# A change to a kernel

A Trainium2 kernel in raw Bass. Each change is traced through the code before it is run; then its result is given, and at the end why.

## The inputs

From the reference program:

~~~python
kernel_name = 'mk_adj_ffn_d2_adj_r2_eb9c73'
~~~

The reference program's inputs, by name, type and shape:

~~~text
x: float32 [4096, 128]
adj: float32 [4096, 4096]
L0_gnn_W: float32 [128, 128]
L0_gnn_b: float32 [128]
L0_ffn_W_in: float32 [128, 644]
L0_ffn_conv_w: float32 [384, 4]
L0_ffn_conv_b: float32 [384]
L0_ffn_dt_bias: float32 [4]
L0_ffn_A_log: float32 [4]
L0_ffn_D: float32 [4]
L0_ffn_norm_w: float32 [256]
L0_ffn_W_out: float32 [256, 128]
L0_ffn_W_lin: float32 [128, 128]
L0_ffn_b_lin: float32 [128]
L1_gnn_x2: float32 [4096, 128]
L1_gnn_eps1: float32 [1]
L1_gnn_eps2: float32 [1]
L1_gnn_W1: float32 [3, 128, 128]
L1_gnn_b1: float32 [3, 128]
L1_gnn_W2: float32 [3, 128, 128]
L1_gnn_b2: float32 [3, 128]
L1_gnn_Wm: float32 [128, 256]
L1_gnn_bm: float32 [128]
L1_ffn_Wr: float32 [128, 8]
L1_ffn_br: float32 [8]
L1_ffn_W1: float32 [8, 128, 128]
L1_ffn_b1: float32 [8, 128]
L1_ffn_g1: float32 [8, 128]
L1_ffn_be1: float32 [8, 128]
L1_ffn_m1: float32 [8, 128]
L1_ffn_v1: float32 [8, 128]
L1_ffn_W2: float32 [8, 128, 128]
L1_ffn_b2: float32 [8, 128]
L1_ffn_g2: float32 [8, 128]
L1_ffn_be2: float32 [8, 128]
L1_ffn_m2: float32 [8, 128]
L1_ffn_v2: float32 [8, 128]
L1_ffn_Wo: float32 [8, 128, 128]
L1_ffn_bo: float32 [8, 128]
~~~

## The kernel

This version passes the check below. Parts that the changes do not touch are left out, as marked.

~~~python
from contextlib import ExitStack
import concourse.bass as bass
from concourse import mybir
ALU = mybir.AluOpType
ACT = mybir.ActivationFunctionType
AX_X = mybir.AxisListType.X
F32 = mybir.dt.float32
F16 = mybir.dt.float16
BF16 = mybir.dt.bfloat16
T = 4096
D = 128
P = 128
NT = T // P
BT = 512
NB = T // BT
C = BT // P
GJ = 2
G = NT // GJ
SLOTS = 8
NBUF = 4
DI, DS, NH, HD = 256, 64, 4, 64
# ... lines 22 to 33 stand in the diff
    ("ident", P), ("barred", P), ("last", P), ("ones", P),
    ("g0_b", D), ("bm", D), ("b_lin", D), ("br", E),
    ("conv_w", 3 * TAPS), ("conv_b", 3), ("skip", 2), ("norm_w", 2), ("eps1", 1), ("eps2", 1),
    ("mlp1_b", 3), ("mlp2_b", 3),
# ... lines 38 to 49 left out
def ts(i, n):
    return bass.ts(i, n)
def wait(eng, sem, value):
    if isinstance(value, int) and value <= 0:
        return
    eng.wait_ge(sem, value)
def build(nc, x_in, x2_in, adj_in, par_in, out):
    with ExitStack() as ctx:
        def sb(name, shape):
            return ctx.enter_context(nc.sbuf_tensor(name, shape, F32))
        def sbt(name, shape, dtype):
            return ctx.enter_context(nc.sbuf_tensor(name, shape, dtype))
        def bank(name):
            return ctx.enter_context(nc.psum_tensor(name, [P, BT], F32))
        def sem(name):
            return ctx.enter_context(nc.semaphore(name))
        par = sb("par", [P, PARAMS])
# ... lines 67 to 72 stand in the diff
        dis = sb("dis", [P, NT])
        stats = sb("stats", [P, C, 6])
# ... lines 75 to 78 left out
        neg_half = sb("neg_half", [P, 2 * E])
        xhat = sb("xhat", [P, C, D])
# ... lines 81 to 88 stand in the diff
        gain = sb("gain", [P, 2])
        hid = [wide[:, i] for i in range(3)]
# ... lines 91 to 102 left out
        dt_row = wide[0:NH, 6]
        da_row = sb("da_row", [NH, BT])
        mid = sbt("mid", [NH, BT], BF16)
        rows = sbt("rows", [P, BT], BF16)
        pick = sbt("pick", [P, NH, P], BF16)
# ... lines 108 to 121 stand in the diff
        ssq = sb("ssq", [P, C])
        msq = sb("msq", [P, C])
        rms = sb("rms", [P, C])
        state = sb("state", [DS, DI])
# ... lines 126 to 132 stand in the diff
            a, b = COL[name]
            return par[0:rows, a + lo:(a + hi if hi is not None else b)]
# ... lines 135 to 143 stand in the diff
        b2, b3, b4, b5, b6, b7 = (bank(f"b{i}_ps") for i in range(2, 8))
        ident = pc("ident")
        par_loaded = sem("par_loaded")
        experts_loaded = sem("experts_loaded")
# ... lines 148 to 163 stand in the diff
        prep_dve = sem("prep_dve")
# ... lines 165 to 171 stand in the diff
                  "x2 x1b st_ps stmul st fhi flo").split()
        p1 = {n: sem("p1_" + n) for n in names1}
        names2 = ("z_sb mlp_ps h mg_ps xm x3 xt_ps xt_sb xt_hi xt_lo gl_ps lg mx sub ex sum rcp gate gt_ps gt_sb gb_ps gb "
                  "w1_ps h1 w2_ps h2 wo_ps acc").split()
        p2 = {n: sem("p2_" + n) for n in names2}
# ... lines 177 to 185 left out
        def counted(ph, b, q, kinds):
            before = sum(NB * sum(k in kinds for k in KINDS[i]) for i in range(ph))
            return before + b * sum(k in kinds for k in KINDS[ph]) + sum(k in kinds for k in KINDS[ph][:q + 1])
        def strip_loaded(ph, b, q):
            return 16 * ((ph * NB + b) * (G // SLOTS) + q // SLOTS + 1)
        def wait_strip_freed(eng, ph, b, q):
            kind = KINDS[ph][q]
            if kind == "F":
# ... lines 194 to 225 stand in the diff
                        wait_strip_freed(sp, ph, b, q - SLOTS)
                    elif not isinstance(b, int) or b > 0:
                        wait_strip_freed(sp, ph, b - 1, q + G - SLOTS)
# ... lines 229 to 239 stand in the diff
                    load(ph, b)
        @block.tensor
        def _(pe):
            def mm(o, l, r, start=True, stop=True, **k):
                return nc.tensor.matmul(o, l, r, start=start, stop=stop, **k)
            def adjacency(ph, b, lo, hi, stationary, halved, free_sem):
                for q in range(lo, hi):
                    if q == 0:
                        wait(pe, free_sem, b)
                    split = KINDS[ph][q] != "F"
                    if split:
                        wait(pe, lo_done[KINDS[ph][q]], counted(ph, b, q, KINDS[ph][q]))
                    else:
                        wait(pe, adj_loaded[q % SLOTS], strip_loaded(ph, b, q))
                    for j in range(GJ):
                        i = q * GJ + j
                        first, last = i == 0, i == NT - 1
# ... lines 257 to 263 stand in the diff
                    ins.then_inc(split_used if split else adj_used, 1)
            def transposes(src, dst, n, done):
# ... lines 266 to 322 stand in the diff
            pe.wait_ge(prep_pool, 8)
            def chunk_scores(a, c):
# ... lines 325 to 332 left out
                nc.tensor.transpose(b4[:, DI:DI + DS], bs[:, cc], pc("ident", 0, DS, rows=DS)).then_inc(p1["xT_ps"], 1)
# ... lines 334 to 338 left out
                for h in range(NH):
                    mm(b5[:, h * P:(h + 1) * P], pick[:, h, :], rows[:, cc], start=False, stop=False, skip_group_check=True)
                    ins = mm(b5[:, h * P:(h + 1) * P], rows[:, cc], unpick[:, h, :], start=False, stop=(h == NH - 1),
# ... lines 342 to 345 left out
            def chunk_outputs(a, c):
# ... lines 347 to 360 left out
                for h in range(NH):
                    ins = mm(b6[:, h * HD:(h + 1) * HD], decay[i][:, h, :], xdt[i][:, h * HD:(h + 1) * HD],
# ... lines 363 to 378 left out
            def iter1(b, here, before):
# ... lines 380 to 398 left out
                if before:
# ... lines 400 to 409 left out
                    for c in range(C):
                        bk = (b6, b7)[c // 2]
                        ins = mm(bk[:, c % 2 * DI:(c % 2 + 1) * DI], xhat_t[:, c * P:(c + 1) * P], pc("w_in", 0, DI))
# ... lines 413 to 415 left out
                if before:
# ... lines 417 to 419 left out
                    for k, src in enumerate((acum, dt_row[:])):
                        for c in range(C):
                            ins = nc.tensor.transpose(b5[:, (k * C + c) * NH:(k * C + c + 1) * NH],
# ... lines 423 to 430 left out
                for step in range(C + 3):
                    if before:
# ... lines 433 to 437 left out
                            chunk_turn(a, step - 2)
                        if step < C:
# ... lines 440 to 446 stand in the diff
            iter1(NB, False, True)
            pe.wait_ge(p1["flo"], NB)
            pe.wait_ge(p1["x2"], C * NB)
# ... lines 450 to 465 left out
            def expert_out(a, e):
# ... lines 467 to 469 left out
                for c in range(C):
                    ins = mm(b7[:, c * D:(c + 1) * D], h2[e % 2][:, c * P:(c + 1) * P], pc("ewo", e * D, (e + 1) * D))
                ins.then_inc(p2["wo_ps"], 1)
            def iter2(b, here, before):
# ... lines 474 to 481 left out
                if before:
# ... lines 483 to 489 left out
                    for c in range(C):
                        ins = mm(b3[:, c * D:(c + 1) * D], hid[2][:, c * P:(c + 1) * P], pc("wm", 0, D))
# ... lines 492 to 498 left out
                    for c in range(C):
                        ins = mm(b3[:, c * E:(c + 1) * E], xhat_t[:, c * P:(c + 1) * P], pc("wr"))
                    ins.then_inc(p2["gl_ps"], 1)
                    fill(1)
                    for e in range(E + 2):
# ... lines 504 to 507 left out
                        if e == 2:
                            wait(pe, p2["gate"], b)
                            for c in range(C):
                                ins = nc.tensor.transpose(b3[0:E, c * P:(c + 1) * P], gate[:, c, :], ident)
                            ins.then_inc(p2["gt_ps"], 1)
                        if e == 3:
                            wait(pe, p2["gt_sb"], b)
                            for c in range(C):
                                ins = mm(b3[:, c * D:(c + 1) * D], gate_t[:, c * P:(c + 1) * P], pc("bo", rows=E))
# ... lines 517 to 526 left out
            with pe.Fori(2, NB) as b:
                iter2(b, True, True)
            iter2(NB, False, True)
        @block.scalar
        def _(act):
# ... lines 532 to 584 stand in the diff
                A(feat16[:, ts(a, C), 0, :], fresh[:], ACT.Copy).then_inc(p1["fhi"], 1)
            def iter1(b, here, upcoming):
# ... lines 587 to 589 left out
                wait(act, split_used, block_done(1, a))
                wait(act, p1["zt_ps"], a)
                if isinstance(b, int) and b == 1:
                    wait(act, p0["mlp_ps"], 3 * NB)
                A(z_t[:], acc_ps[:], ACT.Copy).then_inc(p1["z_sb"], 1)
# ... lines 595 to 636 left out
                for step in range(C + 2):
# ... lines 638 to 648 left out
                    if step >= 2:
# ... lines 650 to 653 left out
                        A(y_t[i][:], y2[i][:], ACT.Square, accum_out=ssq[:, c:c + 1]).then_inc(p1["ssq"], 1)
                        wait(act, p1["yT_ps"], n + 1)
                        wait(act, p1["ssq"], n + 1)
                        A(y_t[i][:], b7[:, 0:DI], ACT.Copy).then_inc(p1["yT"], 1)
                    hi(min(at[step] + 2, G), min(at[step + 1] + 2, G))
                    if step == C:
# ... lines 660 to 667 stand in the diff
                iter1(b, (1, b), (1, b + 1))
            iter1(NB - 1, (1, NB - 1), (2, 0))
            iter1(NB, (2, 0), (2, 1))
            next_halves(NB - 1)
            def iter2(b, here, upcoming):
# ... lines 673 to 676 left out
                wait(act, split_used, block_done(2, a))
                wait(act, p2["mlp_ps"], 3 * a)
# ... lines 679 to 715 left out
        def _(dve):
            V = nc.vector
            def norm_stats(n, tile):
                norm_sums(n, tile)
                norm_aggregate(n)
# ... lines 721 to 725 left out
            def norm_aggregate(n):
                wait(dve, ln_norm, 4 * n)
# ... lines 728 to 731 left out
            def norm_apply(n, tile, dst):
                wait(dve, ln_rstd, n + 1)
                for c in range(C):
# ... lines 735 to 755 stand in the diff
                    V.tensor_scalar(skip_d[:, k, :], ident, pc("skip", k, k + 1), None, ALU.mult).then_inc(prep_dve, 1)
                dve.wait_ge(prep_pe, 1)
                for k in range(2):
                    V.tensor_scalar(w_ol[:, k, :], b6[:, k * P:(k + 1) * P], pc("norm_w", k, k + 1), None, ALU.mult).then_inc(prep_dve, 1)
                V.memset(rows[:], 0.0).then_inc(rows_set, 1)
                V.tensor_copy(pick[:], pc("pick").unsqueeze(2).broadcast_to([P, NH, P])).then_inc(rows_set, 1)
                V.tensor_scalar(unpick[:], pc("pick").unsqueeze(2).broadcast_to([P, NH, P]), -1.0, None, ALU.mult).then_inc(rows_set, 1)
                V.tensor_copy(ident16[:], ident).then_inc(rows_set, 1)
                V.tensor_copy(barred[:], pc("barred")).then_inc(rows_set, 1)
            def rows4(ap):
# ... lines 766 to 819 stand in the diff
                wait(dve, ln_norm, 4 * (NB + 2 * a + 2))
                wait(dve, p1["fhi"], a + 1)
                V.tensor_tensor(feat16[:, ts(a, C), 1, :], fresh[:], feat16[:, ts(a, C), 0, :], ALU.subtract).then_inc(p1["flo"], 1)
            def iter1(b, here, upcoming):
# ... lines 824 to 828 left out
                if late:
                    wait(dve, p1["x2"], C * a)
# ... lines 831 to 870 left out
                            V.tensor_tensor_scan(acum[:, cc], pc("ones", rows=NH), da_row[:, cc], 0.0, ALU.mult, ALU.add).then_inc(p1["scan"], 1)
# ... lines 872 to 899 left out
                for step in range(C + 3):
# ... lines 901 to 915 left out
                    if step < C:
# ... lines 917 to 919 left out
                        V.tensor_tensor(decay[i][:], decay[i][:], b2[:, 0:P].unsqueeze(1).broadcast_to([P, NH, P]), ALU.mult).then_inc(p1["m"], 1)
                    if step == C + 2:
                        make_lo(dve, "V", *upcoming, 0, 2)
                    if step >= 3:
# ... lines 924 to 927 left out
                        V.scalar_tensor_tensor(out=x[:, t0 + c, :], in0=tr_ps[:, 0:D], scalar=rms[:, c:c + 1], in1=x[:, t0 + c, :],
                                               op0=ALU.mult, op1=ALU.add).then_inc(p1["x2"], 1)
                    if step == 1:
# ... lines 931 to 938 stand in the diff
            iter1(NB - 1, (1, NB - 1), (2, 0))
            iter1(NB, (2, 0), (2, 1))
            n = 3 * NB - 1
            dve.wait_ge(p1["x2"], C * NB)
# ... lines 943 to 1007 left out
        def _(pool):
            Q = nc.gpsimd
            def norm_rstd(n):
                wait(pool, ln_aggr, 4 * n + 4)
                wait(pool, ln_rstd, n)
                hold(Q)
                Q.tensor_scalar(var[:], mv[:, :, 1], LN_EPS, None, ALU.add).then_inc(ln_var, 1)
                wait(pool, ln_var, n + 1)
                Q.tensor_tensor(rstd[:], var[:], neg_half[:, 0:C], ALU.pow).then_inc(ln_rstd, 1)
# ... lines 1017 to 1035 left out
            def degrees(a):
                wait(pool, p0["deg"], a + 1)
                d = p0["dis"]
                hold(Q)
                Q.tensor_scalar(dg[:, 0, :], deg[:], 0.0, None, ALU.is_equal).then_inc(d, 1)
                wait(pool, d, 5 * a + 1)
                Q.tensor_tensor(dg[:, 1, :], deg[:], dg[:, 0, :], ALU.add).then_inc(d, 1)
                Q.tensor_scalar(dg[:, 3, :], dg[:, 0, :], -1.0, 1.0, ALU.mult, ALU.add).then_inc(d, 1)
                wait(pool, d, 5 * a + 3)
                Q.tensor_tensor(dg[:, 2, :], dg[:, 1, :], neg_half[:, 0:C], ALU.pow).then_inc(d, 1)
                wait(pool, d, 5 * a + 4)
                Q.tensor_tensor(dis[:, ts(a, C)], dg[:, 2, :], dg[:, 3, :], ALU.mult).then_inc(d, 1)
            def own_share(a):
                tb = ts(a, C)
                wait(pool, p0["s32"], 4 * a + 4)
                wait(pool, p0["sx"], 2 * a)
                hold(Q)
                Q.tensor_tensor(decay[1][:], fresh[:], dis[:, tb].unsqueeze(2).broadcast_to([P, C, D]), ALU.mult).then_inc(p0["sx"], 1)
# ... lines 1054 to 1079 stand in the diff
                    norm_rstd(NB + 2 * a - 1)
                norm_rstd(NB + 2 * a)
                make_lo(pool, "Q", *here, LEAD, 8)
                tb = ts(a, C)
                wait(pool, ln_norm, 4 * (NB + 2 * a + 1))
                hold(Q)
                Q.tensor_tensor(x[:, tb, :], x[:, tb, :], pc("b_lin").unsqueeze(1).broadcast_to([P, C, D]), ALU.add).then_inc(p1["x1b"], 1)
                make_lo(pool, "Q", *here, 8, 12)
                for step in range(C + 2):
# ... lines 1089 to 1108 left out
                    if step >= 2:
# ... lines 1110 to 1113 left out
                        Q.tensor_scalar(msq[:, c:c + 1], ssq[:, c:c + 1], 1.0 / DI, RMS_EPS, ALU.mult, ALU.add).then_inc(p1["rv"], 1)
                        wait(pool, p1["rv"], n + 1)
                        wait(pool, p1["x2"], C * a)
# ... lines 1117 to 1124 stand in the diff
            iter1(NB - 1, (1, NB - 1), (2, 0))
            iter1(NB, (2, 0), None)
            norm_rstd(3 * NB - 1)
            make_lo(pool, "Q", 2, 0, 12, G)
# ... lines 1129 to 1152 left out
def kernel(**inputs):
# ... lines 1154 to 1167 left out
    for part in range(3):
# ... lines 1169 to 1191 left out
    put("mlp2_w", v["L1_gnn_W2"].transpose(2, 0, 1).reshape(D, 3 * D))
    put("wm", v["L1_gnn_Wm"].reshape(D, 2, D).transpose(2, 1, 0).reshape(D, 2 * D))
    put("wr", v["L1_ffn_Wr"])
    put("ew1", v["L1_ffn_W1"].transpose(1, 0, 2).reshape(D, E * D))
# ... lines 1196 to 1202 stand in the diff
    args = [nc.dram_tensor(n, a.shape, mybir.dt.from_np(a.dtype), kind="ExternalInput").ap() for n, a in arrays.items()]
    res = nc.dram_tensor("out_dram", (NB, P, C, D), F32, kind="ExternalOutput").ap()
# ... lines 1205 to 1207 left out
~~~

## The check

Each version is built for the chip and then run in the instruction-level simulator with its race detector on. The run must end, and the outputs must be finite and agree with the reference within bounds. A version can fail by a data race, a semaphore race, a deadlock, NaN or inf, wrong values, a read of memory that it has not written, or a refusal by the build. The simulator fills memory that was never written with NaN and refuses most reads of bytes that still belong to an earlier tile.

## Change 1, to the kernel above

~~~diff
--- before.py
+++ after.py
@@ -22,12 +22,12 @@
 TAPS = 4
 E = 8
 LN_EPS, RMS_EPS, BN_EPS = 1e-5, 1e-5, 1e-3
-KINDS = ["FQ" * 8, "FVFQFQFQFQFVFVFV", "VVQVVVQVQVQVVVQV"]
+KINDS = ["V" * 16, "FVFQFQFQFQFVFVFV", "VVQVVVQVQVQVVVQV"]
 CHUNK_FILL = (1, 0, 1, 1, 1, 1, 0)
 EXPERT_FILL = (0, 1, 1, 0, 1, 0, 1, 1, 1, 0)
-SUMS = G // 2
 EARLY = G - 2
 LEAD = 4
+NBUF0, LEAD0 = 8, 6
 SPLITS = [sum(k != "F" for k in kinds) for kinds in KINDS]
 assert all(n % NBUF == 0 for n in SPLITS) and all(k[-1] != "F" for k in KINDS)
 _WIDTHS = [
@@ -67,6 +67,7 @@
         ring = sb("ring", [P, SLOTS, GJ, BT])
         x = sb("x", [P, NT, D])
         halves = sbt("halves", [P, NBUF, 2, GJ, BT], F16)
+        union = sb("union", [P, 4, GJ * BT])
         sup = sb("sup", [P, NT, D])
         feat = sb("feat", [P, NT, D])
         side = sb("side", [P, NT, D])
@@ -81,8 +82,12 @@
         xhat_t = sb("xhat_t", [P, BT])
         z_t = sb("z_t", [P, BT])
         xt16 = sbt("xt16", [P, 2, BT], F16)
-        work = sb("work", [P, 7, BT])
-        part, pair, colsum = [work[:, 2 * k:2 * k + 2] for k in range(2)], work[:, 4:6], work[:, 6]
+        work = union[:, 0:3].rearrange("p a (b t) -> p (a b) t", b=2)
+        spans = union[:, 3]
+        halves0 = union[:].bitcast(F16).rearrange("p n (k j t) -> p n k j t", k=2, j=GJ)
+        colsum = sb("colsum", [P, BT])
+        ones16 = sbt("ones16", [P, 32], F16)
+        share = sb("share", [P, 1])
         wide = sb("wide", [P, 7, BT])
         deg = sb("deg", [P, C])
         dg = sb("dg", [P, 4, C])
@@ -108,14 +113,14 @@
         unpick = sbt("unpick", [P, NH, P], BF16)
         ident16 = sbt("ident16", [P, P], BF16)
         barred = sbt("barred", [P, P], BF16)
-        acum = work[0:NH, 6]
+        acum = colsum[0:NH, :]
         cols = sb("cols", [P, 2, C, NH])
         dec = sb("dec", [P, 3, C * NH])
         dece = sb("dece", [P, 3, C * NH])
         decay = [sb(f"decay{i}", [P, NH, P]) for i in range(2)]
         xt = [sb(f"xt{i}", [P, DI + DS]) for i in range(2)]
-        xdt = [sb(f"xdt{i}", [P, DI]) for i in range(2)]
-        xdd = [sb(f"xdd{i}", [P, DI]) for i in range(2)]
+        xdt = [spans[:, i * DI:(i + 1) * DI] for i in range(2)]
+        xdd = [spans[:, (2 + i) * DI:(3 + i) * DI] for i in range(2)]
         y = [sb(f"y{i}", [P, DI]) for i in range(2)]
         y2 = [sb(f"y2{i}", [P, DI]) for i in range(2)]
         y_t = [sb(f"y_t{i}", [P, DI]) for i in range(2)]
@@ -126,7 +131,7 @@
         lg = sb("lg", [P, 3, C, E])
         red = sb("red", [P, 3, C])
         gate = sb("gate", [P, C, E])
-        gate_t = work[0:E, 6]
+        gate_t = colsum[0:E, :]
         h1 = [wide[:, 3 + i] for i in range(2)]
         h2 = [wide[:, 5 + i] for i in range(2)]
         def pc(name, lo=0, hi=None, rows=P):
@@ -135,9 +140,9 @@
         def as_halves(t):
             return t[:].bitcast(F16).rearrange("p t (k d) -> p t k d", k=2)
         sup16, feat16 = as_halves(sup), as_halves(feat)
+        x2_stage = side
         ew1_stage = side[:, NT - E:, :]
         ew1_16 = pc("ew1").bitcast(F16).rearrange("p (e k d) -> p e k d", e=E, k=2)
-        x2_stage = wide[:, 0:4].rearrange("p a (b j d) -> p (a b) j d", b=2, j=GJ)
         fresh = decay[0]
         acc_ps = bank("acc_ps")
         tr_ps = bank("tr_ps")
@@ -148,16 +153,15 @@
         ew1_split = sem("ew1_split")
         x_loaded = sem("x_loaded")
         x_rest_loaded = sem("x_rest_loaded")
-        x2_loaded = sem("x2_loaded")
-        x2_odd_loaded = sem("x2_odd_loaded")
-        x2_split = sem("x2_split")
+        x2_loaded = [sem(f"x2_loaded{k}") for k in range(4)]
+        x2_hi = sem("x2_hi")
+        x2_lo = sem("x2_lo")
         rows_set = sem("rows_set")
         adj_loaded = [sem(f"adj_loaded{q}") for q in range(SLOTS)]
         adj_used = sem("adj_used")
         split_used = sem("split_used")
         hi_done = sem("hi_done")
         lo_done = {"V": sem("lo_done_v"), "Q": sem("lo_done_q")}
-        adj_summed = sem("adj_summed")
         out_stored = sem("out_stored")
         consts_set = sem("consts_set")
         prep_pe = sem("prep_pe")
@@ -165,7 +169,7 @@
         prep_act = sem("prep_act")
         prep_pool = sem("prep_pool")
         ln_stats, ln_aggr, ln_var, ln_rstd, ln_norm = (sem(n) for n in ("ln_stats", "ln_aggr", "ln_var", "ln_rstd", "ln_norm"))
-        names0 = "xt_ps deg_ps sup_ps mlp_ps mg_ps z_sb xt_sb h part colsum sup deg mg dis s32 shi slo sx sf".split()
+        names0 = "acc xt_ps deg_ps sup_ps mlp_ps mg_ps z_sb xt_sb h colsum sup deg mg dis s32 shi slo sx sf".split()
         p0 = {n: sem("p0_" + n) for n in names0}
         names1 = ("z_sb zt_ps x1 xt_ps xt_sb proj_ps zp_ps xbc dtact dtexp dtln dtrow scan zs conv carry act cols_ps cols "
                   "end_ps dec dece xT_ps xT rb_ps ee gt_ps m rest mid rows xdt xdd y_ps y0 y y2 ssq rv rms yT_ps yT o_ps "
@@ -194,32 +198,33 @@
                 wait(eng, adj_used, counted(ph, b, q, "F"))
             else:
                 wait(eng, lo_done[kind], counted(ph, b, q, kind))
-            if ph == 0:
-                wait(eng, adj_summed, G // 2 * b + q // 2 + 1)
         def block_done(ph, b):
             return counted(ph, b, G - 1, "VQ")
         def buffer(ph, q):
-            return (counted(ph, 0, q, "VQ") - 1) % NBUF
+            n = counted(ph, 0, q, "VQ") - 1
+            if ph == 0:
+                n = n % NBUF0
+                return halves[:, n] if n < NBUF else halves0[:, n - NBUF]
+            return halves[:, n % NBUF]
         def make_hi(act, ph, b, lo, hi):
             for q in range(lo, hi):
                 if KINDS[ph][q] == "F":
                     continue
                 wait(act, adj_loaded[q % SLOTS], strip_loaded(ph, b, q))
-                wait(act, split_used, counted(ph, b, q, "VQ") - NBUF)
-                nc.scalar.activation(halves[:, buffer(ph, q), 0], ring[:, q % SLOTS], ACT.Copy).then_inc(hi_done, 1)
+                wait(act, split_used, counted(ph, b, q, "VQ") - (NBUF0 if ph == 0 else NBUF))
+                nc.scalar.activation(buffer(ph, q)[:, 0], ring[:, q % SLOTS], ACT.Copy).then_inc(hi_done, 1)
         def make_lo(eng, kind, ph, b, lo, hi):
             for q in range(lo, hi):
                 if KINDS[ph][q] != kind:
                     continue
                 wait(eng, adj_loaded[q % SLOTS], strip_loaded(ph, b, q))
                 wait(eng, hi_done, counted(ph, b, q, "VQ"))
-                eng.tensor_tensor(halves[:, buffer(ph, q), 1], ring[:, q % SLOTS], halves[:, buffer(ph, q), 0],
+                eng.tensor_tensor(buffer(ph, q)[:, 1], ring[:, q % SLOTS], buffer(ph, q)[:, 0],
                                   ALU.subtract).then_inc(lo_done[kind], 1)
         block = ctx.enter_context(nc.Block())
         @block.sync
         def _(sp):
-            featv = feat[:].rearrange("p (s e j) d -> p s e j d", e=2, j=GJ)
-            stagev = x2_stage
+            chunk = NT // 4
             def load(ph, b):
                 for q in range(G):
                     if q >= SLOTS:
@@ -229,11 +234,10 @@
                     elif ph > 0:
                         wait_strip_freed(sp, ph - 1, NB - 1, q + G - SLOTS)
                     sp.dma_start(ring[:, q % SLOTS], adj_in[b, q]).then_inc(adj_loaded[q % SLOTS], 16)
-                    if ph == 0 and isinstance(b, int) and q == 0:
-                        for j in range(GJ):
-                            sp.dma_start(featv[:, :, 0, j], x2_in[0, j]).then_inc(x2_loaded, 16)
-            for j in range(GJ):
-                sp.dma_start(stagev[:, :, j], x2_in[1, j]).then_inc(x2_odd_loaded, 16)
+                    if ph == 0 and isinstance(b, int) and b == 0 and q in (1, 3, 5):
+                        k = (q + 1) // 2
+                        sp.dma_start(x2_stage[:, ts(k, chunk), :], x2_in[:, ts(k, chunk), :]).then_inc(x2_loaded[k], 16)
+            sp.dma_start(x2_stage[:, 0:chunk, :], x2_in[:, 0:chunk, :]).then_inc(x2_loaded[0], 16)
             for ph in range(3):
                 load(ph, 0)
                 with sp.Fori(1, NB) as b:
@@ -257,7 +261,7 @@
                         if not split:
                             ins = mm(acc_ps[:], stationary[:, i, :], ring[:, q % SLOTS, j, :], start=first, stop=last)
                             continue
-                        hi_lo = halves[:, buffer(ph, q)]
+                        hi_lo = buffer(ph, q)
                         mm(acc_ps[:], halved[:, i, 0, :], hi_lo[:, 0, j, :], start=first, stop=False)
                         mm(acc_ps[:], halved[:, i, 0, :], hi_lo[:, 1, j, :], start=False, stop=False)
                         ins = mm(acc_ps[:], halved[:, i, 1, :], hi_lo[:, 0, j, :], start=False, stop=last)
@@ -266,57 +270,104 @@
                 for c in range(n):
                     ins = nc.tensor.transpose(dst[:, c * P:(c + 1) * P], src(c), ident)
                 ins.then_inc(done, 1)
-            def iter0(b, here, before):
-                if before:
-                    wait(pe, p0["colsum"], SUMS * b)
-                    wait(pe, p0["deg"], b - 1)
-                    for c in range(C):
-                        ins = mm(b5[:, c:c + 1], colsum[:, c * P:(c + 1) * P], pc("ones", 0, 1))
-                    ins.then_inc(p0["deg_ps"], 1)
-                if here:
-                    adjacency(0, b, 0, 1, feat, feat16, p0["z_sb"])
-                    if isinstance(b, int) and b == 0:
-                        pe.wait_ge(x2_split, 4)
-                    adjacency(0, b, 1, 4, feat, feat16, None)
-                    if isinstance(b, int) and b == 0:
-                        pe.wait_ge(par_loaded, 16)
-                    wait(pe, ln_norm, 4 * (b + 1))
-                    transposes(lambda c: xhat[:, c, :], tr_ps, C, p0["xt_ps"])
-                for l in range(3):
-                    if before:
-                        if l == 0:
-                            wait(pe, p0["z_sb"], b)
-                            wait(pe, p0["h"], 3 * (b - 1))
+            def strips0(b, q0):
+                for q in (q0, q0 + 1):
+                    if q == 0:
+                        wait(pe, p0["z_sb"], b)
+                    wait(pe, lo_done["V"], counted(0, b, q, "V"))
+                    hi_lo = buffer(0, q)
+                    for j in range(GJ):
+                        i = q * GJ + j
+                        mm(acc_ps[:], feat16[:, i, 0, :], hi_lo[:, 0, j, :], start=i == 0, stop=False)
+                        mm(acc_ps[:], feat16[:, i, 0, :], hi_lo[:, 1, j, :], start=False, stop=False)
+                        ins = mm(acc_ps[:], feat16[:, i, 1, :], hi_lo[:, 0, j, :], start=False, stop=i == NT - 1)
+                    if q == G - 1:
+                        ins.then_inc(p0["acc"], 1)
+                if q0 == 0:
+                    wait(pe, p0["colsum"], b)
+                for q in (q0, q0 + 1):
+                    hi_lo = buffer(0, q)
+                    for g in range(2 * GJ):
+                        ins = mm(b7[32 * g:32 * (g + 1), :], ones16[:], hi_lo[:, g % 2, g // 2, :],
+                                 start=q == 0, stop=q == G - 1, tile_position=(0, 32 * g))
+                ins.then_inc(split_used, 2)
+            def degrees(a):
+                wait(pe, p0["colsum"], a + 1)
+                wait(pe, p0["deg"], a)
+                for c in range(C):
+                    ins = mm(b5[:, c:c + 1], colsum[:, c * P:(c + 1) * P], share[:])
+                ins.then_inc(p0["deg_ps"], 1)
+            def turn(b):
+                wait(pe, ln_norm, 4 * (b + 1))
+                wait(pe, p0["xt_sb"], b)
+                transposes(lambda c: xhat[:, c, :], tr_ps, C, p0["xt_ps"])
+            def support(b):
+                wait(pe, p0["xt_sb"], b + 1)
+                wait(pe, p0["sup"], b)
+                for c in range(C):
+                    ins = mm(b3[:, c * D:(c + 1) * D], xhat_t[:, c * P:(c + 1) * P], pc("g0_w"))
+                ins.then_inc(p0["sup_ps"], 1)
+            def mlp(a, l):
+                if l == 0:
+                    wait(pe, p0["z_sb"], a + 1)
+                wait(pe, p0["h"], 3 * a + l)
+                mm(b2[:], pc("mlp2_w", l * D, (l + 1) * D), z_t[:] if l == 0 else hid[l - 1][:]).then_inc(p0["mlp_ps"], 1)
+            def merge(a):
+                wait(pe, p0["h"], 3 * a + 3)
+                wait(pe, p0["mg"], a)
+                for c in range(C):
+                    ins = mm(b4[:, c * D:(c + 1) * D], hid[2][:, c * P:(c + 1) * P], pc("wm", D, 2 * D))
+                ins.then_inc(p0["mg_ps"], 1)
+            def iter0(b, before, follows):
+                first = isinstance(b, int) and b == 0
+                for k in range(G // 2):
+                    if first and k % 2 == 0:
+                        pe.wait_ge(x2_lo, k // 2 + 1)
+                    strips0(b, 2 * k)
+                    if k == 0:
+                        if before:
+                            degrees(b - 1)
+                            mlp(b - 1, 0)
+                    if k == 1:
+                        if first:
+                            pe.wait_ge(par_loaded, 16)
+                            turn(0)
                         else:
-                            wait(pe, p0["h"], 3 * (b - 1) + l)
-                        mm(b2[:], pc("mlp2_w", l * D, (l + 1) * D), z_t[:] if l == 0 else hid[l - 1][:]).then_inc(p0["mlp_ps"], 1)
-                    if here:
-                        adjacency(0, b, 4 * l + 4, 4 * l + (8 if l < 2 else 6), feat, feat16, None)
-                    if here and l == 0:
-                        wait(pe, p0["xt_sb"], b + 1)
-                        wait(pe, p0["sup"], b)
-                        for c in range(C):
-                            ins = mm(b3[:, c * D:(c + 1) * D], xhat_t[:, c * P:(c + 1) * P], pc("g0_w"))
-                        ins.then_inc(p0["sup_ps"], 1)
-                if before:
-                    wait(pe, p0["h"], 3 * b)
-                    wait(pe, p0["mg"], b - 1)
-                    for c in range(C):
-                        ins = mm(b4[:, c * D:(c + 1) * D], hid[2][:, c * P:(c + 1) * P], pc("wm", D, 2 * D))
-                    ins.then_inc(p0["mg_ps"], 1)
-                if here:
-                    adjacency(0, b, 14, 16, feat, feat16, None)
-            pe.wait_ge(x2_loaded, 32)
-            iter0(0, True, False)
+                            support(b)
+                    if k == 2:
+                        if first:
+                            support(0)
+                        if before:
+                            mlp(b - 1, 1)
+                    if k == 4 and before:
+                        mlp(b - 1, 2)
+                    if k == 6 and before:
+                        merge(b - 1)
+                if follows:
+                    turn(b + 1)
+            pe.wait_ge(consts_set, 4)
+            iter0(0, False, True)
             for k in range(2):
                 ins = mm(b6[:, k * P:(k + 1) * P], pc("w_out_t", k * P, (k + 1) * P), pc("w_lin"))
             ins.then_inc(prep_pe, 1)
-            iter0(1, True, True)
-            with pe.Fori(2, NB) as b:
+            with pe.Fori(1, NB - 1) as b:
                 iter0(b, True, True)
-            iter0(NB, False, True)
+            iter0(NB - 1, True, False)
+            pe.wait_ge(p0["z_sb"], NB)
+            pe.wait_ge(p0["sf"], NB - 1)
+            pe.wait_ge(p0["slo"], NB - 1)
+            adjacency(1, 0, 0, 2, sup, sup16, None)
+            degrees(NB - 1)
+            mlp(NB - 1, 0)
+            adjacency(1, 0, 2, 6, sup, sup16, None)
+            mlp(NB - 1, 1)
+            adjacency(1, 0, 6, 10, sup, sup16, None)
+            mlp(NB - 1, 2)
+            adjacency(1, 0, 10, 14, sup, sup16, None)
+            merge(NB - 1)
             pe.wait_ge(p0["sf"], NB)
             pe.wait_ge(p0["slo"], NB)
+            adjacency(1, 0, 14, G, sup, sup16, None)
             pe.wait_ge(p0["mg"], NB)
             pe.wait_ge(rows_set, 5)
             pe.wait_ge(prep_dve, 7)
@@ -440,7 +491,6 @@
                             chunk_scores(a, step)
                     fill(at, at + CHUNK_FILL[step])
                     at += CHUNK_FILL[step]
-            iter1(0, True, False)
             iter1(1, True, True)
             with pe.Fori(2, NB) as b:
                 iter1(b, True, True)
@@ -532,53 +582,75 @@
             A = nc.scalar.activation
             ew = COL["ew1"][0]
             act.dma_start(x[:, 0:C, :], x_in[:, 0:C, :]).then_inc(x_loaded, 16)
-            act.wait_ge(x2_loaded, 32)
+            def split_x2(k):
+                act.wait_ge(x2_loaded[k], 16)
+                A(feat16[:, ts(k, NT // 4), 0, :], x2_stage[:, ts(k, NT // 4), :], ACT.Copy).then_inc(x2_hi, 1)
+            split_x2(0)
             act.dma_start(par[:, 0:ew], par_in[:, 0:ew]).then_inc(par_loaded, 16)
             act.dma_start(x[:, C:, :], x_in[:, C:, :]).then_inc(x_rest_loaded, 16)
-            make_hi(act, 0, 0, 0, LEAD)
+            make_hi(act, 0, 0, 0, 2)
+            split_x2(1)
+            make_hi(act, 0, 0, 2, 4)
+            split_x2(2)
+            make_hi(act, 0, 0, 4, 6)
+            split_x2(3)
             act.wait_ge(par_loaded, 16)
             A(a_neg[:, 0:1], pc("a_log", rows=NH), ACT.Exp).then_inc(prep_act, 1)
-            def iter0(b, here, before, upcoming):
-                if before:
-                    if isinstance(b, int) and b == 1:
-                        act.wait_ge(prep_dve, 2)
-                    wait(act, split_used, block_done(0, b - 1))
-                    wait(act, p0["mlp_ps"], 3 * (b - 1))
-                    A(z_t[:], acc_ps[:], ACT.Identity, scale=gain[:, 1:2]).then_inc(p0["z_sb"], 1)
-                if here:
-                    make_hi(act, 0, b, LEAD, 6)
-                    wait(act, p0["xt_ps"], b + 1)
-                    wait(act, p0["sup_ps"], b)
-                    A(xhat_t[:], tr_ps[:], ACT.Copy).then_inc(p0["xt_sb"], 1)
-                    make_hi(act, 0, b, 6, 8)
-                for l in range(3):
-                    if before:
-                        wait(act, p0["mlp_ps"], 3 * (b - 1) + l + 1)
-                        if l == 2:
-                            wait(act, p0["mg_ps"], b - 1)
-                        A(hid[l][:], b2[:], ACT.Relu, bias=pc("mlp2_b", l, l + 1)).then_inc(p0["h"], 1)
-                    if here and l < 2:
-                        make_hi(act, 0, b, 4 * l + 4 + LEAD, 4 * l + 8 + LEAD)
-                if before:
-                    a = b - 1
-                    wait(act, p0["dis"], 5 * a + 5)
-                    wait(act, p0["sx"], 2 * a)
-                    wait(act, p0["slo"], a)
-                    for c in range(C):
-                        A(fresh[:, c, :], sup[:, 4 * a + c, :], ACT.Copy, scale=dis[:, ts(4 * a + c, 1)]).then_inc(p0["s32"], 1)
-                    wait(act, p0["s32"], 4 * a + 4)
-                    A(sup[:, ts(2 * a, GJ), :], fresh[:, 0:GJ, :], ACT.Copy).then_inc(p0["sf"], 1)
-                    A(sup16[:, ts(2 * a + 1, GJ), 0, :], fresh[:, GJ:, :], ACT.Copy).then_inc(p0["shi"], 1)
-                if upcoming:
-                    make_hi(act, *upcoming, 0, LEAD)
-            iter0(0, True, False, (0, 1))
+            def mean(a):
+                wait(act, p0["acc"], a + 1)
+                wait(act, p0["mlp_ps"], 3 * a)
+                A(z_t[:], acc_ps[:], ACT.Identity, scale=gain[:, 1:2]).then_inc(p0["z_sb"], 1)
+            def turned(b):
+                wait(act, p0["xt_ps"], b + 1)
+                wait(act, p0["sup_ps"], b)
+                A(xhat_t[:], tr_ps[:], ACT.Copy).then_inc(p0["xt_sb"], 1)
+            def layer(a, l):
+                wait(act, p0["mlp_ps"], 3 * a + l + 1)
+                if l == 2:
+                    wait(act, p0["mg_ps"], a)
+                A(hid[l][:], b2[:], ACT.Relu, bias=pc("mlp2_b", l, l + 1)).then_inc(p0["h"], 1)
+            def support(a):
+                wait(act, p0["dis"], 5 * a + 5)
+                wait(act, p0["sx"], 2 * a)
+                wait(act, p0["slo"], a)
+                for c in range(C):
+                    A(fresh[:, c, :], sup[:, 4 * a + c, :], ACT.Copy, scale=dis[:, ts(4 * a + c, 1)]).then_inc(p0["s32"], 1)
+                wait(act, p0["s32"], 4 * a + 4)
+                A(sup[:, ts(2 * a, GJ), :], fresh[:, 0:GJ, :], ACT.Copy).then_inc(p0["sf"], 1)
+                A(sup16[:, ts(2 * a + 1, GJ), 0, :], fresh[:, GJ:, :], ACT.Copy).then_inc(p0["shi"], 1)
+            make_hi(act, 0, 0, LEAD0, 8)
+            turned(0)
+            make_hi(act, 0, 0, 8, G)
+            make_hi(act, 0, 1, 0, LEAD0)
+            act.wait_ge(x2_lo, 4)
             act.dma_start(ew1_stage, par_in[:, ew:ew + E * D].rearrange("p (e d) -> p e d", e=E)).then_inc(experts_loaded, 16)
             act.dma_start(par[:, ew + E * D:], par_in[:, ew + E * D:]).then_inc(experts_loaded, 16)
-            iter0(1, True, True, (0, 2))
-            with act.Fori(2, NB - 1) as b:
-                iter0(b, True, True, (0, b + 1))
-            iter0(NB - 1, True, True, (1, 0))
-            iter0(NB, False, True, None)
+            def iter0(b):
+                mean(b - 1)
+                turned(b)
+                make_hi(act, 0, b, LEAD0, 8)
+                layer(b - 1, 0)
+                make_hi(act, 0, b, 8, 12)
+                layer(b - 1, 1)
+                make_hi(act, 0, b, 12, 14)
+                support(b - 1)
+                make_hi(act, 0, b, 14, G)
+                layer(b - 1, 2)
+            act.wait_ge(prep_dve, 2)
+            with act.Fori(1, NB - 1) as b:
+                iter0(b)
+                make_hi(act, 0, b + 1, 0, LEAD0)
+            iter0(NB - 1)
+            make_hi(act, 1, 0, 0, LEAD)
+            mean(NB - 1)
+            layer(NB - 1, 0)
+            make_hi(act, 1, 0, LEAD, 8)
+            support(NB - 1)
+            layer(NB - 1, 1)
+            make_hi(act, 1, 0, 8, 12)
+            layer(NB - 1, 2)
+            make_hi(act, 1, 0, 12, G)
+            make_hi(act, 1, 1, 0, LEAD)
             at = [sum(CHUNK_FILL[:k]) + 11 for k in range(C + 3)]
             def next_halves(a):
                 wait(act, ln_norm, 4 * (NB + 2 * a + 2))
@@ -660,8 +732,6 @@
                         make_hi(act, *upcoming, 0, 2)
                 if here != (2, 0):
                     make_hi(act, *upcoming, 2, LEAD)
-            make_hi(act, 1, 0, LEAD, G)
-            make_hi(act, 1, 1, 0, LEAD)
             act.wait_ge(p1["carry"], 3)
             iter1(1, (1, 1), (1, 2))
             with act.Fori(2, NB - 1) as b:
@@ -735,21 +805,24 @@
                     V.tensor_scalar(dst(c), tile(c), mv[:, c, 0:1], rstd[:, c:c + 1], ALU.subtract, ALU.mult).then_inc(ln_norm, 1)
             V.memset(neg_half[:], -0.5).then_inc(consts_set, 1)
             V.memset(state[:], 0.0).then_inc(consts_set, 1)
-            dve.wait_ge(consts_set, 2)
-            dve.wait_ge(x2_odd_loaded, 32)
-            odd = feat16.rearrange("p (s e j) k d -> p s e j k d", e=2, j=GJ)[:, :, 1]
-            for j in range(GJ):
-                V.tensor_copy(odd[:, :, j, 0], x2_stage[:, :, j]).then_inc(x2_split, 1)
-            dve.wait_ge(x2_split, 2)
-            for j in range(GJ):
-                V.tensor_tensor(odd[:, :, j, 1], x2_stage[:, :, j], odd[:, :, j, 0], ALU.subtract).then_inc(x2_split, 1)
+            V.memset(ones16[:], 1.0).then_inc(consts_set, 1)
+            V.memset(share[:], 1.0 / 32).then_inc(consts_set, 1)
+            dve.wait_ge(consts_set, 4)
+            def split_x2(k):
+                dve.wait_ge(x2_hi, k + 1)
+                t = ts(k, NT // 4)
+                V.tensor_tensor(feat16[:, t, 1, :], x2_stage[:, t, :], feat16[:, t, 0, :], ALU.subtract).then_inc(x2_lo, 1)
+            split_x2(0)
+            make_lo(dve, "V", 0, 0, 0, 2)
+            split_x2(1)
             dve.wait_ge(x_loaded, 16)
             norm_stats(0, lambda c: x[:, c, :])
             norm_apply(0, lambda c: x[:, c, :], lambda c: xhat[:, c, :])
-            def prepare():
+            def prepare_gain():
                 dve.wait_ge(par_loaded, 16)
                 V.tensor_scalar(gain[:, 0:1], pc("eps1"), 1.0, 1.0, ALU.add, ALU.add).then_inc(prep_dve, 1)
                 V.tensor_scalar(gain[:, 1:2], pc("eps2"), 1.0, 1.0, ALU.add, ALU.add).then_inc(prep_dve, 1)
+            def prepare():
                 dve.wait_ge(prep_act, 1)
                 V.tensor_scalar(a_neg[:, 1:2], a_neg[:, 0:1], -1.0, None, ALU.mult).then_inc(prep_dve, 1)
                 for k in range(2):
@@ -766,54 +839,82 @@
                 return ap[:].rearrange("p (c d) -> p c d", c=C)
             def bias4(name):
                 return pc(name).unsqueeze(1).broadcast_to([P, C, D])
-            def iter0(b, here, before, follows):
-                if before:
-                    wait(dve, p0["deg_ps"], b)
-                    wait(dve, p0["dis"], 5 * (b - 1))
-                    V.tensor_scalar(deg[:], b5[:, 0:C], 1.0, None, ALU.add).then_inc(p0["deg"], 1)
-                if here:
-                    for k in range(G // 2):
-                        for q in (2 * k, 2 * k + 1):
-                            wait(dve, adj_loaded[q % SLOTS], strip_loaded(0, b, q))
-                        dst = part[k % 2] if k else pair
-                        wait(dve, p0["colsum"], SUMS * b + max(k - 2, 0))
-                        s0 = 2 * k % SLOTS
-                        V.tensor_tensor(dst, ring[:, s0], ring[:, s0 + 1], ALU.add).then_inc(adj_summed, 1)
-                        if k:
-                            wait(dve, adj_summed, G // 2 * b + k + 1)
-                            wait(dve, p0["colsum"], SUMS * b + k - 1)
-                            V.tensor_tensor(pair, pair, part[k % 2], ALU.add).then_inc(p0["colsum"], 1)
-                        if k == 1 and follows:
-                            if isinstance(b, int) and b == 0:
-                                dve.wait_ge(x_rest_loaded, 16)
-                            norm_stats(b + 1, lambda c: x[:, 4 * (b + 1) + c, :])
-                        if k == 4:
-                            wait(dve, p0["sup_ps"], b + 1)
-                            V.tensor_tensor(sup[:, ts(b, C), :], rows4(b3), bias4("g0_b"), ALU.add).then_inc(p0["sup"], 1)
-                        if k == 6 and follows:
-                            wait(dve, p0["xt_ps"], b + 1)
-                            norm_apply(b + 1, lambda c: x[:, 4 * (b + 1) + c, :], lambda c: xhat[:, c, :])
-                    wait(dve, p0["colsum"], SUMS * b + SUMS - 1)
-                    wait(dve, p0["deg_ps"], b)
-                    V.tensor_tensor(colsum, pair[:, 0], pair[:, 1], ALU.add).then_inc(p0["colsum"], 1)
-                if before:
-                    a = b - 1
-                    wait(dve, p0["mg_ps"], b)
-                    V.tensor_tensor(side[:, ts(a, C), :], rows4(b4), bias4("bm"), ALU.add).then_inc(p0["mg"], 1)
-                    wait(dve, p0["shi"], b)
-                    odd = ts(2 * a + 1, GJ)
-                    V.tensor_tensor(sup16[:, odd, 1, :], fresh[:, GJ:, :], sup16[:, odd, 0, :], ALU.subtract).then_inc(p0["slo"], 1)
-            iter0(0, True, False, True)
+            def row_sums(a):
+                wait(dve, split_used, block_done(0, a))
+                wait(dve, p0["deg_ps"], a)
+                V.tensor_copy(colsum[:], b7[:]).then_inc(p0["colsum"], 1)
+            def degree(a):
+                wait(dve, p0["deg_ps"], a + 1)
+                wait(dve, p0["dis"], 5 * a)
+                V.tensor_scalar(deg[:], b5[:, 0:C], 1.0, None, ALU.add).then_inc(p0["deg"], 1)
+            def support(b):
+                wait(dve, p0["sup_ps"], b + 1)
+                V.tensor_tensor(sup[:, ts(b, C), :], rows4(b3), bias4("g0_b"), ALU.add).then_inc(p0["sup"], 1)
+            def merged(a):
+                wait(dve, p0["mg_ps"], a + 1)
+                V.tensor_tensor(side[:, ts(a, C), :], rows4(b4), bias4("bm"), ALU.add).then_inc(p0["mg"], 1)
+            def support_lo(a):
+                wait(dve, p0["shi"], a + 1)
+                odd = ts(2 * a + 1, GJ)
+                V.tensor_tensor(sup16[:, odd, 1, :], fresh[:, GJ:, :], sup16[:, odd, 0, :], ALU.subtract).then_inc(p0["slo"], 1)
+            def next_stats(b):
+                norm_stats(b, lambda c: x[:, 4 * b + c, :])
+            def next_apply(b):
+                wait(dve, p0["xt_ps"], b)
+                norm_apply(b, lambda c: x[:, 4 * b + c, :], lambda c: xhat[:, c, :])
+            make_lo(dve, "V", 0, 0, 2, 4)
+            split_x2(2)
+            make_lo(dve, "V", 0, 0, 4, 6)
+            split_x2(3)
+            make_lo(dve, "V", 0, 0, 6, 8)
+            prepare_gain()
+            dve.wait_ge(x_rest_loaded, 16)
+            next_stats(1)
+            make_lo(dve, "V", 0, 0, 8, 10)
+            support(0)
+            make_lo(dve, "V", 0, 0, 10, 14)
+            next_apply(1)
+            make_lo(dve, "V", 0, 0, 14, G)
+            make_lo(dve, "V", 0, 1, 0, LEAD0)
+            def iter0(b, follows):
+                row_sums(b - 1)
+                make_lo(dve, "V", 0, b, LEAD0, 8)
+                degree(b - 1)
+                make_lo(dve, "V", 0, b, 8, 10)
+                if follows:
+                    next_stats(b + 1)
+                support(b)
+                make_lo(dve, "V", 0, b, 10, 13)
+                if follows:
+                    next_apply(b + 1)
+                make_lo(dve, "V", 0, b, 13, 15)
+                support_lo(b - 1)
+                make_lo(dve, "V", 0, b, 15, G)
+            iter0(1, True)
+            make_lo(dve, "V", 0, 2, 0, LEAD0 - 2)
+            merged(0)
+            make_lo(dve, "V", 0, 2, LEAD0 - 2, LEAD0)
             prepare()
-            iter0(1, True, True, True)
             dve.wait_ge(experts_loaded, 32)
             V.tensor_copy(ew1_16[:, :, 0], ew1_stage).then_inc(ew1_split, 1)
             dve.wait_ge(ew1_split, 1)
             V.tensor_tensor(ew1_16[:, :, 1], ew1_stage, ew1_16[:, :, 0], ALU.subtract).then_inc(ew1_split, 1)
             with dve.Fori(2, NB - 1) as b:
-                iter0(b, True, True, True)
-            iter0(NB - 1, True, True, False)
-            iter0(NB, False, True, False)
+                iter0(b, True)
+                make_lo(dve, "V", 0, b + 1, 0, LEAD0 - 2)
+                merged(b - 1)
+                make_lo(dve, "V", 0, b + 1, LEAD0 - 2, LEAD0)
+            iter0(NB - 1, False)
+            make_lo(dve, "V", 1, 0, 0, LEAD)
+            merged(NB - 2)
+            row_sums(NB - 1)
+            degree(NB - 1)
+            make_lo(dve, "V", 1, 0, LEAD, 10)
+            support_lo(NB - 1)
+            make_lo(dve, "V", 1, 0, 10, 12)
+            merged(NB - 1)
+            make_lo(dve, "V", 1, 0, 12, G)
+            make_lo(dve, "V", 1, 1, 0, 2)
             for k in range(3):
                 V.memset(xbc[k][:, 0:TAPS - 1], 0.0).then_inc(p1["carry"], 1)
             def next_halves(a):
@@ -931,8 +1032,6 @@
                         lo(12, 14)
                     if step == 3:
                         lo(14, G)
-            make_lo(dve, "V", 1, 0, 0, G)
-            make_lo(dve, "V", 1, 1, 0, 2)
             iter1(1, (1, 1), (1, 2))
             with dve.Fori(2, NB - 1) as b:
                 iter1(b, (1, b), (1, b + 1))
@@ -1054,26 +1153,22 @@
                 wait(pool, p0["sx"], 2 * a + 1)
                 hold(Q)
                 Q.tensor_tensor(x[:, tb, :], x[:, tb, :], decay[1][:], ALU.add).then_inc(p0["sx"], 1)
-            def iter0(b, before, upcoming, norm):
-                if before:
-                    degrees(b - 1)
-                make_lo(pool, "Q", 0, b, LEAD, 8)
-                if norm:
-                    norm_rstd(b + 1)
-                make_lo(pool, "Q", 0, b, 8, G)
-                if before:
-                    own_share(b - 1)
-                if upcoming:
-                    make_lo(pool, "Q", *upcoming, 0, LEAD)
-            make_lo(pool, "Q", 0, 0, 0, LEAD)
-            iter0(0, False, (0, 1), True)
+            norm_rstd(1)
             batch_norm()
-            iter0(1, True, (0, 2), True)
-            with pool.Fori(2, NB - 1) as b:
-                iter0(b, True, (0, b + 1), True)
-            iter0(NB - 1, True, None, False)
+            def iter0(b):
+                degrees(b - 1)
+                norm_rstd(b + 1)
+                own_share(b - 1)
+            with pool.Fori(1, NB - 1) as b:
+                iter0(b)
+            degrees(NB - 2)
+            own_share(NB - 2)
+            make_lo(pool, "Q", 1, 0, 0, LEAD)
             degrees(NB - 1)
+            make_lo(pool, "Q", 1, 0, LEAD, 6)
             own_share(NB - 1)
+            make_lo(pool, "Q", 1, 0, 6, G)
+            make_lo(pool, "Q", 1, 1, 0, LEAD)
             def iter1(b, here, upcoming):
                 a = b - 1
                 if not isinstance(b, int) or b > 1:
@@ -1117,8 +1212,6 @@
                         Q.tensor_tensor(rms[:, c:c + 1], msq[:, c:c + 1], neg_half[:, 0:1], ALU.pow).then_inc(p1["rms"], 1)
                 if upcoming:
                     make_lo(pool, "Q", *upcoming, 0, LEAD)
-            make_lo(pool, "Q", 1, 0, 0, G)
-            make_lo(pool, "Q", 1, 1, 0, LEAD)
             iter1(1, (1, 1), (1, 2))
             with pool.Fori(2, NB - 1) as b:
                 iter1(b, (1, b), (1, b + 1))
@@ -1196,7 +1289,7 @@
     put("ew2", v["L1_ffn_W2"].transpose(1, 0, 2).reshape(D, E * D))
     put("ewo", v["L1_ffn_Wo"].transpose(1, 0, 2).reshape(D, E * D))
     x = np.ascontiguousarray(v["x"].reshape(NT, P, D).transpose(1, 0, 2))
-    x2 = np.ascontiguousarray(v["L1_gnn_x2"].reshape(G // 2, 2, GJ, P, D).transpose(1, 2, 3, 0, 4))
+    x2 = np.ascontiguousarray(v["L1_gnn_x2"].reshape(NT, P, D).transpose(1, 0, 2))
     arrays = {"x_dram": x, "x2_dram": x2,
               "adj_dram": adj, "par_dram": par}
     nc = bacc.Bacc("TRN2", target_bir_lowering=False, num_devices=1)
~~~

### Trace

**Step 1. The diff, hunk by hunk.**
- Constants: `KINDS[0]` becomes sixteen "V"; `SUMS` goes; `NBUF0, LEAD0 = 8, 6`.
- Buffers: `union` [P,4,1024] fp32 carries `work`, `spans` (`xdt`, `xdd`) and `halves0`. `colsum`, `ones16` and `share` become tensors; `acum` and `gate_t` alias `colsum`. `x2_stage` becomes `side`.
- Semaphores: `x2_loaded[4]`, `x2_hi`, `x2_lo`, `p0["acc"]`; `adj_summed`, `x2_split` and `p0["part"]` go.
- Helpers: `buffer` returns an AP; `make_hi` in phase 0 waits `counted - 8`.
- SP: x2 arrives in four chunks.
- PE: `strips0` puts row sums in `b7`; `degrees`, `turn`, `support`, `mlp` and `merge` are placed anew; phase 1 block 0 is interleaved with the tail of phase 0.
- ACT, DVE, Pool: the same reordering; `iter1(0)` and its separate `make_hi`/`make_lo` calls are folded into the tail.
- Host: x2 is laid out [P, NT, D].

**Step 2. Space and views.** Removed: `work` 14336 B plus four 1024 B tensors, 18432 B. Added: 16384 + 2048 + 64 + 4 = 18500 B. Growth is about 68 B before padding. One `halves0` buffer is 2·2·512·2 = 4096 B, one row of `union`, so the bitcast fits.

**Step 3. Is x2 split before PE reads it?** Each chunk has its own semaphore, value 16. ACT writes hi after `x2_loaded[k]`, DVE writes lo after `x2_hi >= k+1`, and PE waits `x2_lo >= k//2+1` at k = 0, 2, 4, 6. Pair k reads tiles 4k to 4k+3; a chunk holds 8 tiles. The expert weights overwrite `side` tiles 24 to 31 only after `act.wait_ge(x2_lo, 4)`. `merged(6)`, the first merge to touch tile 24, follows the `ew1_split` operations on DVE. These accesses are ordered.

**Step 4. Can a phase-0 halves buffer be overwritten early?** Strip q of block b has count 16b+q+1 and hi waits for that minus 8. At q = 8, b = 0 the wait is 1; `split_used` reaches 2 after pair (0,1), on its last ones matmul. The Trainium skill's TensorE page says matmuls complete in program order, so both strips are consumed. Phase 1's first split strip has count 129, waits for 125, and reuses buffer 0, last held by count 121. That is conservative.

**Step 5. Row sums in `b7`.** Group g writes partitions 32g to 32g+31 with one start at q = 0. The skill's PSUM page gives the zero region as bank × written quadrants, so four starts do not disturb each other. The last matmul of a block lifts `split_used` to 16(a+1), `row_sums(a)` waits for it, and the next block writes `b7` only after `wait(pe, p0["colsum"], b)`. Each sum stands on 32 rows and `share` is 1/32, so the degree is right. `then_inc(split_used, 2)` is unlike the increments of 1 elsewhere; the skill's overview says compute semaphores increment by 1, which leaves a build question that the printed lines do not settle.

**Step 6. Does the middle of phase 0 progress, b = 3?** ACT's `layer(2,0)` needs `mlp_ps` 7, issued after strips 0 and 1, whose halves were led. `make_hi` 8 to 11 needs `split_used` up to 52, pair 1. `layer(2,1)` needs pair 2. ACT's `support(2)` needs `dis` 15 from Pool, which needs DVE's `degree(2)`, placed before DVE's strips 8 and 9. `layer(2,2)` follows strips 8, 9. DVE's `merged(2)` comes after block 3's strips are all made, so PE reaches `merge(2)` after strip 13 freely. No cycle appears here.

**Step 7. First trips.** ACT makes hi 0 to 5, then 6, 7 (led), then `turned(0)`, which needs `xt_ps` 1, after pair (2,3). DVE's `next_stats(1)` waits only on loads and the statistics chain. Pool's `norm_rstd(0)` is in left-out lines; Pool's printed part continues with `norm_rstd(1)`. `prep_dve` totals 2+1+2+2 = 7, matching PE's wait of 7.

**Step 8. The tail, PE against DVE.** NB = 4096/512 = 8. `KINDS[1]` is "FVFQFQFQFQFVFVFV": V at 1, 11, 13, 15 and Q at 3, 5, 7, 9. PE runs:
`adjacency(1, 0, 6, 10, ...)`, `mlp(NB - 1, 2)`, `adjacency(1, 0, 10, 14, ...)`, `merge(NB - 1)`.
DVE runs:
`make_lo(dve, "V", 1, 0, 10, 12)`, `merged(NB - 1)`, `make_lo(dve, "V", 1, 0, 12, G)`.
Can DVE pass `merged(7)`? It does `wait(dve, p0["mg_ps"], a + 1)`, value 8. Blocks 1 to 7 ran `merge(0)` to `merge(6)`, giving 7. The eighth increment is in `merge(7)`, after PE's strips 10 to 13.

**Step 9. Can PE finish strips 10 to 13 first?** Strip 13 is split, so PE executes `wait(pe, lo_done["V"], counted(1, 0, 13, "V"))`. Phase 0 contributes 8·16 = 128, and strips 1, 11, 13 make it 131. DVE has made strips 1 and 11 by then: 130. The 131st increment is in `make_lo(..., 12, G)`, behind `merged(7)`. Pool's `make_lo` increments only `lo_done["Q"]`, so nothing else supplies it. PE waits for 131, DVE waits for `mg_ps` 8: a cycle.

**Step 10. Is the tail before that point reachable?** `row_sums(7)` needs 128, reached. PE's `degrees(7)` needs `colsum` 8; Pool's `degrees(7)` needs `deg` 8; ACT's `support(7)` needs `dis` 40 and `slo` 7. Hi 9 and 11 need `split_used` 129 and 130, from strips 1 and 3. Pool makes lo 7 and 9 after `own_share(7)`, which needs `s32` 32 from ACT. All are met, so both engines arrive at the cycle.

**Step 11. Phase-1 aliases.** `work`, `xdt` and `xdd` overlay `halves0`, whose last read is the phase-0 count 128; their writes in `iter1` come after the tail. Some of those lines are left out, and the hang precedes them.

**Step 12. Weighing.** The increment of 2 is an uncertain build matter. The cycle of steps 8 and 9 holds on every schedule, since both queues are fixed in order and each semaphore has one source. The forecast is a hang at strip 13 of phase 1 block 0.

Verdict before the run: it deadlocks (chance of passing: 3 in 100).

### Result

The version deadlocked.

~~~text
DeadlockException: Deadlock detected!
simulate(): machine quiescent with 18 timeline(s) still parked — deadlock:
  Core 0: DVE waits for PE, PE waits for DVE.
  The program has branches, so an instruction said to be still to come may never run.
  Core 0: DVE is stuck at I-5017 (TensorTensor, kernel.py:855): p0_mg_ps (Sem141) is 7 and must be >= 8. PE I-1337 (Matmult, kernel.py:248) would add 1, but comes 10 instructions after I-1326, where PE is stuck.
  Core 0: PE is stuck at I-1326 (Matmult, kernel.py:248): lo_done_v (Sem123) is 130 and must be >= 131. DVE I-5020 (TensorTensor, kernel.py:222) would add 1, but comes 2 instructions after I-5017, where DVE is stuck; 57 more instructions would add to it.
  Core 0: SP is stuck a
~~~

## Trying a fix

Steps 8 and 9 found this. The message's p0_mg_ps at 7 of 8 is DVE in merged(NB - 1); lo_done_v at 130 of 131 is PE at strip 13. The SP line is cut. The repair here puts strip 13's low half before that merge wait.

~~~diff
--- before.py
+++ after.py
@@ -912,7 +912,7 @@
             make_lo(dve, "V", 1, 0, LEAD, 10)
             support_lo(NB - 1)
-            make_lo(dve, "V", 1, 0, 10, 12)
+            make_lo(dve, "V", 1, 0, 10, 14)
             merged(NB - 1)
-            make_lo(dve, "V", 1, 0, 12, G)
+            make_lo(dve, "V", 1, 0, 14, G)
             make_lo(dve, "V", 1, 1, 0, 2)
             for k in range(3):
~~~

DVE now supplies the 131st low half before waiting for mg_ps 8. Its hi_done wait of 135 is met by ACT after layer(7, 2), whose matmul follows strip 9, so no new cycle appears. Strip 15 follows the merge, as on PE. Counts and space stay unchanged. The remaining risk lies in phase 1, which the hang cut off: the union and colsum aliases meet writes in left-out lines. Chance of passing: 82 in 100.

The patched version passed the check.

The run ended and passed, so the cycle is gone and the outputs, which need the part of phase 1 that the hang had cut off, agree with the reference within bounds; the patched version was not run on a chip. The patch cures the fault. It gives up only the merge's old place ahead of strip 13's low half on DVE; strip 15 stays behind it, and the interleaved tail stands. The forecast's doubt about left-out lines did not come true.

## Why change 1 failed

The rule comes from the code: each engine's instructions stand in one fixed order, so a wait cannot end when its only remaining source stands, on another engine, behind a wait whose own only remaining source comes after the first wait. Before the change, the last block's work that is now in `merge` and `merged` stood in `iter0(NB, ...)`, ahead of every phase 1 strip on PE and on DVE. The Trainium skill's page on debugging hangs lists unsatisfiable semaphore waits as a cause, so a chip would hang too (not run).

The trace in hindsight. The verdict was right, by the real cause; steps 8 and 9 decided it and hold. Step 10 recounts as well: hi 9 and 11 wait for 133 − 4 = 129 and 134 − 4 = 130. Step 7 on `norm_rstd(0)` and step 11 on the `iter1` writes rested partly on left-out lines. The open doubt in step 5, `then_inc(split_used, 2)`, is settled for the build and the simulator: the failing run got past all the phase 0 strips, and the patched version keeps the line and passes. That increment was not run on a chip.

To carry over. When work is moved or interleaved across engines, as one phase's tail with the next phase's strips here, write out each engine's order around every handoff. Check that the only remaining producer for a wait does not stand behind another wait whose result, directly or through other engines, can come only after the first wait ends.
